# A change to a kernel

A Trainium2 kernel in Tile for eight cores. Each change is traced through the code before it is run; then its result is given, and at the end why.

## The inputs

From the reference program:

~~~python
kernel_name = 'mk_hybrid_d1_jaxref_r8_5054dd'
~~~

The reference program's inputs, by name, type and shape, before any split over the cores:

~~~text
L0_attn_a_x: bfloat16 [16, 256, 128]
L0_attn_a_Wq: bfloat16 [128, 128]
L0_attn_a_bq: bfloat16 [128]
L0_attn_a_Wk: bfloat16 [128, 128]
L0_attn_a_bk: bfloat16 [128]
L0_attn_a_Wv: bfloat16 [128, 128]
L0_attn_a_bv: bfloat16 [128]
L0_attn_b_w_tor: bfloat16 [128, 128]
L0_attn_b_b_tor: bfloat16 [128]
L0_attn_b_in_proj_w: bfloat16 [384, 128]
L0_attn_b_in_proj_b: bfloat16 [384]
L0_attn_b_out_w: bfloat16 [128, 128]
L0_attn_b_out_b: bfloat16 [128]
L0_ffn_Wr: bfloat16 [128, 8]
L0_ffn_Wg: bfloat16 [8, 128, 512]
L0_ffn_Wu: bfloat16 [8, 128, 512]
L0_ffn_Wd: bfloat16 [8, 512, 128]
~~~

## The kernel

This version passes the check below.

~~~python
from contextlib import ExitStack
import ml_dtypes
import numpy as np
import concourse.bass as bass
import concourse.tile as tile
from concourse import mybir
F32 = mybir.dt.float32
BF = mybir.dt.bfloat16
HF = mybir.dt.float16
I32 = mybir.dt.int32
A = mybir.AluOpType
ACT = mybir.ActivationFunctionType
X = mybir.AxisListType.X
EPS = 1e-5
SC8 = 1.0 / float(np.sqrt(8.0))
DSC = 1.0 / float(np.sqrt(12.0))
def input_shard_spec():
    return {"L0_attn_a_x": (None, ("core_a", "core_b"), None)}
NA = 128 + 128 + 128
NBC = 512 + 512 + 512 + 512
def _consts():
    a = np.zeros((128, NA), np.float32)
    c = np.zeros((128, NBC), np.float32)
    ring = np.zeros((16, 16), np.float32)
    for i in range(16):
        ring[i, i] += 1.0
        ring[i, (i + 1) % 16] += 1.0
        ring[i, (i - 1) % 16] += 1.0
    seq = np.repeat(np.arange(16), 2)
    pos = np.tile(np.arange(2), 16)
    bias = np.where(pos[:, None] == pos[None, :], ring[seq][:, seq], -30000.0)
    for p in range(128):
        j = (p // 8) % 4
        a[p, 32 * j : 32 * j + 32] = 1.0
        c[p, 1024 + 32 * (p // 8) : 1024 + 32 * (p // 8) + 32] = 1.0
    a[0:32, 128:256] = np.tile(bias.T, (1, 4))
    a[:, 256:384] = np.eye(128)
    for t in range(4):
        for q in range(32):
            for b2 in range(2):
                c[32 * t + q, 1536 + 128 * (q // 8) + 64 * b2 + 16 * t + 8 * b2 + q % 8] = 1.0
    for p in range(128):
        n = p % 32
        if n < 8:
            t, b2 = divmod(n, 2)
            c[p, 128 * t + 64 * b2 : 128 * t + 64 * b2 + 64] = 1.0
    for jh in range(4):
        for i in range(4):
            o = 512 + 128 * jh + 32 * i
            c[0:32, o : o + 32] = np.eye(32)
            c[32 + 4 * jh + i, o : o + 32] = 1.0
    return a.astype(np.float16), c.astype(np.float16)
POOL_E = ()
EP = 3
LAG = 4
def kernel(tc, ins, outs):
    nc = tc.nc
    P = {k[3:]: v for k, v in ins.items()}
    x = P["attn_a_x"]
    out = outs[0]
    v, s, g, pe = nc.vector, nc.scalar, nc.gpsimd, nc.tensor
    with ExitStack() as es:
        cp = es.enter_context(tc.tile_pool(name="const", bufs=1))
        wk = es.enter_context(tc.tile_pool(name="work", bufs=2))
        ps = es.enter_context(tc.tile_pool(name="psum", bufs=1, space=bass.MemoryType.PSUM))
        NB = {"g": 3, "u": 2, "y": 1, "a0": 1, "a1": 1}
        def bank(tag, dt=F32):
            return ps.tile([128, 512 if dt == F32 else 1024], dt, name="b" + tag, tag=tag, bufs=NB[tag])
        def T(shape, dt=HF, name=None, pool=cp, **k):
            return pool.tile(shape, dt, name=name, **k)
        s.preload_act_table_set("natural_log_exp_and_others")
        xk = T([128, 8, 128], BF, name="xk")
        xr = x.rearrange("b p c -> (b p) c").rearrange("(t r) c -> r t c", r=128)
        nc.sync.dma_start(out=xk[:, 0:4], in_=xr[:, 0:4])
        nc.scalar.dma_start(out=xk[:, 4:8], in_=xr[:, 4:8])
        ca_np, cb_np = _consts()
        ca_d = nc.inline_tensor(ca_np, name="ca_in")
        cb_d = nc.inline_tensor(cb_np, name="cb_in")
        ca = T([128, NA], name="ca")
        cbt = T([128, NBC], name="cbt")
        nc.sync.dma_start(out=ca[:], in_=ca_d[:, :])
        mask4, mask16 = ca[:, 0:128], cbt[:, 1024:1536]
        BMT, I, IP = ca[:, 128:256], ca[:, 256:384], cbt[:, 1536:2048]
        SelA, KM = cbt[:, 0:512], cbt[:, 512:1024]
        pid = nc.partition_id(engines=[mybir.EngineType.PE, mybir.EngineType.SP])
        hb = pid % 2
        wq = T([128, 128], BF, name="wq")
        wkk = T([128, 128], BF, name="wkk")
        wv = T([128, 128], BF, name="wv")
        bq = T([128, 1], BF, name="bq")
        bv = T([128, 128], BF, name="bv")
        nc.scalar.dma_start(out=wq[:], in_=P["attn_a_Wq"][:, :])
        nc.scalar.dma_start(out=bq[:], in_=P["attn_a_bq"].rearrange("(a b) -> a b", b=1))
        nc.scalar.dma_start(out=wkk[:], in_=P["attn_a_Wk"][:, :])
        nc.scalar.dma_start(out=wv[:], in_=P["attn_a_Wv"][:, :])
        nc.sync.dma_start(out=cbt[:], in_=cb_d[:, :])
        nc.sync.dma_start(out=bv[:], in_=P["attn_a_bv"].rearrange("(a b) -> a b", a=1).to_broadcast((128, 128)))
        xo = T([128, 4, 128], BF, name="xo")
        for q in range(4):
            nc.sync.dma_start(out=xo[:, q, :], in_=x[:, bass.ds(hb * 32 + 8 * q, 8), :])
        wr = T([128, 8], BF, name="wr")
        nc.sync.dma_start(out=wr[:], in_=P["ffn_Wr"][:, :])
        Wg = T([128, 8, 512], BF, name="Wg")
        Wu = T([128, 8, 512], BF, name="Wu")
        Wd = T([128, 8, 4, 128], BF, name="Wd")
        for e in range(0, 8, 2):
            nc.sync.dma_start(out=Wg[:, e : e + 2, :], in_=P["ffn_Wg"][e : e + 2].rearrange("e c h -> c e h"))
            nc.sync.dma_start(out=Wu[:, e : e + 2, :], in_=P["ffn_Wu"][e : e + 2].rearrange("e c h -> c e h"))
            nc.sync.dma_start(out=Wd[:, e : e + 2], in_=P["ffn_Wd"][e : e + 2].rearrange("e (p i) c -> p e i c", i=4))
        wtor = T([128, 128], BF, name="wtor")
        win = T([128, 3, 128], BF, name="win")
        wout = T([128, 128], BF, name="wout")
        btor = T([128, 1], BF, name="btor")
        bin_ = T([128, 3], BF, name="bin_")
        bout = T([128, 128], BF, name="bout")
        nc.sync.dma_start(out=wtor[:], in_=P["attn_b_w_tor"][:, :])
        nc.sync.dma_start(out=win[:], in_=P["attn_b_in_proj_w"].rearrange("(a p) e -> p a e", p=128))
        nc.sync.dma_start(out=wout[:], in_=P["attn_b_out_w"][:, :])
        nc.sync.dma_start(out=btor[:], in_=P["attn_b_b_tor"].rearrange("(a b) -> a b", b=1))
        nc.sync.dma_start(out=bin_[:], in_=P["attn_b_in_proj_b"].rearrange("(a p) -> p a", p=128))
        nc.sync.dma_start(out=bout[:], in_=P["attn_b_out_b"].rearrange("(a b) -> a b", a=1).to_broadcast((128, 128)))
        MAGIC = float(0x5F3759DF - (1 << 22))
        mhalf = T([128, 1], F32, name="mhalf")
        g.memset(mhalf[:], -0.5)
        epst = T([128, 1], F32, name="epst")
        g.memset(epst[:], EPS)
        def ln_ops(xin, xn, n, nm, act=(), on_act=False):
            st = T([128, n, 6], F32, name="st" + nm)
            mv = T([128, n, 2], F32, name="mv" + nm)
            rs = T([128, n], F32, name="rs" + nm)
            hx = T([128, n], F32, name="hx" + nm)
            y = rs[:]
            stats = [lambda t=t: v.bn_stats(st[:, t, :], xin[:, t, :]) for t in range(n)]
            stats += [lambda t=t: v.bn_aggr(mv[:, t, :], st[:, t, :]) for t in range(n)]
            if on_act:
                root = [
                    lambda: s.activation(hx[:], mv[:, :, 1], ACT.Ln, bias=epst[:]),
                    lambda: s.activation(y, hx[:], ACT.Exp, scale=-0.5),
                ]
            elif n == 1:
                root = [
                    lambda: g.tensor_scalar(hx[:], mv[:, :, 1], EPS, None, A.add),
                    lambda: g.tensor_tensor(y, hx[:], mhalf[:], A.pow),
                ]
            norm = []
            if act:
                nb = T([128, n], F32, name="nb" + nm)
                root.append(lambda: v.scalar_tensor_tensor(nb[:], mv[:, :, 0], -1.0, y, A.mult, A.mult))
            for t in range(n):
                if t in act:
                    norm.append(lambda t=t: s.activation(xn[:, t, :], xin[:, t, :], ACT.Identity, bias=nb[:, t : t + 1], scale=rs[:, t : t + 1]))
                else:
                    norm.append(lambda t=t: v.tensor_scalar(xn[:, t, :], xin[:, t, :], mv[:, t, 0:1], rs[:, t : t + 1], A.subtract, A.mult))
            return stats, root, norm
        def emit(ops):
            for op in ops:
                op()
        def layernorm(xin, xn, n, nm, act=()):
            for ops in ln_ops(xin, xn, n, nm, act):
                emit(ops)
        xn = T([128, 8, 128], name="xna")
        xnT = T([128, 16, 64], name="xnTa")
        xnTf = xnT[:].rearrange("p b q -> p (b q)")
        kT = T([128, 16, 64], name="kTa")
        vz = T([128, 8, 2, 16, 9], name="vza")
        mA = [T([128, 4, 32], name="mA%d" % h) for h in range(2)]
        for h in range(2):
            g.memset(mA[h][:], 0.0)
        g.memset(vz[:].rearrange("p a b c d -> p (a b c d)"), 0.0)
        for b2 in range(2):
            g.memset(vz[64 * b2 : 64 * b2 + 64, :, b2, :, 8:9], 1.0)
        ENG = mybir.EngineType
        ms = ExitStack()
        ms.enter_context(tc.manual_schedule(engines={ENG.PE, ENG.Activation, ENG.DVE}))
        L = [ln_ops(xk[:, 4 * h : 4 * h + 4], xn[:, 4 * h : 4 * h + 4], 4, "k%d" % h, act=((1, 3), (3,))[h], on_act=True) for h in range(2)]
        def transposes(h):
            pt = bank("a%d" % h, HF)
            for t in range(4):
                pe.transpose(pt[:, 128 * t : 128 * t + 128], xn[:, 4 * h + t, :], I)
            return pt
        bqf = T([128, 1], F32, name="bqf")
        g.tensor_scalar(bqf[:], bq[:], SC8, None, A.mult)
        qT = T([128, 16, 32], name="qTa")
        Qa = T([128, 16, 4, 32], name="Qa")
        def xnt(h, pt):
            s.copy(xnTf[:, 512 * h : 512 * h + 256], pt[:, 0:256])
            v.tensor_copy(xnTf[:, 512 * h + 256 : 512 * h + 512], pt[:, 256:512])
        def keys(h):
            pk = bank("gu"[h])
            pe.matmul(pk[:], lhsT=wkk[:], rhs=xnTf[:, 512 * h : 512 * h + 512], start=True, stop=True)
            return pk
        def keysl(h, pk):
            s.copy(kT[:].rearrange("p b q -> p (b q)")[:, 512 * h : 512 * h + 512], pk[:])
        def queries(h):
            pq = bank("u")
            B = slice(8 * h, 8 * h + 8)
            pe.matmul(pq[:, 0:256].rearrange("p (b q) -> p b q", b=8), lhsT=wq[:], rhs=xnT[:, B, bass.ds(hb * 32, 32)], start=True, stop=True)
            s.activation(qT[:, B].rearrange("p a c -> p (a c)"), pq[:, 0:256], ACT.Identity, bias=bqf[:], scale=SC8)
        def masked(h):
            B = slice(8 * h, 8 * h + 8)
            v.tensor_tensor(Qa[:, B], qT[:, B].rearrange("p b (a q) -> p b a q", a=1).broadcast_to((128, 8, 4, 32)),
                            mask4.rearrange("p (a j q) -> p a j q", a=1, j=4).broadcast_to((128, 8, 4, 32)), A.mult)
        def values(h):
            pv = bank(("y", "a1")[h])
            for t in range(4):
                pe.matmul(pv[:, 128 * t : 128 * t + 128], lhsT=xnTf[:, 128 * (4 * h + t) : 128 * (4 * h + t) + 128], rhs=wv[:], start=True, stop=True)
            for b2 in range(2):
                s.copy(vz[64 * b2 : 64 * b2 + 64, 4 * h : 4 * h + 4, b2, :, 0:8],
                       pv[64 * b2 : 64 * b2 + 64, :].rearrange("p (t h d) -> p t h d", t=4, d=8))
        emit(L[0][0])
        emit(L[0][1][:2])
        emit(L[1][0][:3])
        emit(L[0][1][2:])
        emit(L[0][2])
        emit(L[1][0][3:])
        emit(L[1][1][:2])
        pt0 = transposes(0)
        xnt(0, pt0)
        emit(L[1][1][2:])
        pk0 = keys(0)
        queries(0)
        emit(L[1][2])
        keysl(0, pk0)
        pt1 = transposes(1)
        masked(0)
        xnt(1, pt1)
        pk1 = keys(1)
        queries(1)
        keysl(1, pk1)
        TG = (("a0", "g", "g", "g"), ("u", "u", "y", "a1"))
        AT = [T([128, 4, 4, 4, 32], name="ATa%d" % h) for h in range(2)]
        oa = [T([128, 2, 128], name="oa%d" % h) for h in range(2)]
        def rows(r):
            return slice(32 * r, 32 * r + 32)
        def scores(h):
            S = [bank(TG[h][r]) for r in range(4)]
            for b, r in [(b, r) for rr in ((0, 1), (2, 3)) for b in range(8) for r in rr]:
                if True:
                    pe.matmul(S[r][:, 64 * b : 64 * b + 64], lhsT=Qa[rows(r), 8 * h + b].rearrange("p j q -> p (j q)"),
                              rhs=kT[rows(r), 8 * h + b, :], start=True, stop=True, tile_position=(32 * r, 0))
            return S
        def maxima(h, S):
            for r in range(4):
                v.tensor_reduce(mA[h][:, r, 0:8], S[r][:].rearrange("p (b k) -> p b k", k=64), X, A.max, negate=True)
        mTs = [T([128, 128], name="mTa%d" % h) for h in range(2)]
        def probs_max(h):
            pt = bank(TG[h][0], HF)
            pe.transpose(pt[:, 0:128], mA[h][:].rearrange("p a b -> p (a b)"), I)
            s.copy(mTs[h][:], pt[:, 0:128])
        def probs(h):
            mT = mTs[h]
            S2 = [bank(TG[h][r]) for r in (1, 2, 3, 0)]
            for t in range(4):
                for r in range(4):
                    pe.matmul(S2[r][:, 128 * t : 128 * t + 128], lhsT=SelA[rows(r), 128 * t : 128 * t + 128], rhs=mT[rows(r), :],
                              start=(t == 0), stop=False, tile_position=(32 * r, 0), skip_group_check=True)
            for t in range(4):
                for b2 in range(2):
                    for r in range(4):
                        b = 8 * h + 2 * t + b2
                        pe.matmul(S2[r][64 * b2 : 64 * b2 + 64, 128 * t : 128 * t + 128], lhsT=kT[rows(r), b, :],
                                  rhs=Qa[rows(r), b].rearrange("p j q -> p (j q)"),
                                  start=False, stop=True, tile_position=(32 * r, 64 * b2), skip_group_check=True)
            for r in range(4):
                s.activation(AT[h][:, r].rearrange("p t j q -> p (t j q)"), S2[r][:], ACT.Exp)
        def mix(h):
            O = bank(TG[h][1])
            Ov = O[:, 0:288].rearrange("p (b h d) -> p b h d", b=2, d=9)
            for hh in range(16):
                for t in range(4):
                    pe.matmul(Ov[32 * t : 32 * t + 32, :, hh, :], lhsT=AT[h][:, hh // 4, t, hh % 4, :], rhs=vz[:, 4 * h + t, :, hh, :],
                              start=True, stop=True, tile_position=(0, 32 * t))
            rc = T([128, 2, 16, 1], F32, name="rc%d" % h)
            v.reciprocal(rc[:], Ov[:, :, :, 8:9])
            v.tensor_tensor(oa[h][:].rearrange("p b (h d) -> p b h d", d=8), Ov[:, :, :, 0:8], rc[:].broadcast_to((128, 2, 16, 8)), A.mult)
        xbv = T([128, 4, 128], F32, name="xbv")
        g.tensor_tensor(xbv[:], xo[:], bv[:].rearrange("p (a c) -> p a c", a=1).broadcast_to((128, 4, 128)), A.add)
        S0 = scores(0)
        masked(1)
        values(0)
        values(1)
        maxima(0, S0)
        S1 = scores(1)
        maxima(1, S1)
        probs_max(0)
        probs(0)
        probs_max(1)
        probs(1)
        mix(0)
        mix(1)
        px = bank("a0")
        for qt in range(4):
            for h in range(2):
                for b2 in range(2):
                    pe.matmul(px[64 * h : 64 * h + 64, 128 * qt : 128 * qt + 128], lhsT=IP[:, 128 * qt + 64 * b2 : 128 * qt + 64 * b2 + 64],
                              rhs=oa[h][:, b2, :], start=(b2 == 0 and qt == 0), stop=(b2 == 1), tile_position=(0, 64 * h), skip_group_check=True)
        x1 = [T([128, 1, 128], F32, name="x1%d" % q) for q in range(4)]
        def resid(q):
            v.tensor_tensor(x1[q][:, 0, :], px[:, 128 * q : 128 * q + 128], xbv[:, q, :], A.add)
        resid(0)
        wT = T([128, 3, 128], BF, name="wT")
        woT = T([128, 128], BF, name="woT")
        WB = T([128, 3, 128], name="WB")
        bB = T([128, 1], F32, name="bB")
        bvB = T([128, 1], BF, name="bvB")
        boB = T([128, 128], F32, name="boB")
        bBs = T([128, 1], F32, name="bBs")
        xTz = [T([128, 4, 160], name="xTz%d" % i) for i in range(2)]
        vzb = [T([128, 4, 16, 9], name="vzb%d" % i) for i in range(2)]
        mB = [T([128, 128], name="mB%d" % i) for i in range(2)]
        MT = [T([128, 128], name="MT%d" % i) for i in range(2)]
        nbank = [0]
        def abank(dt=F32):
            nbank[0] ^= 1
            return bank("a%d" % nbank[0], dt)
        def prep_memsets():
            for i in range(2):
                g.memset(xTz[i][:].rearrange("p a b -> p (a b)"), 0.0)
                g.memset(vzb[i][:].rearrange("p a b c -> p (a b c)"), 0.0)
                for k in range(4):
                    g.memset(vzb[i][32 * k : 32 * k + 32, k, :, 8:9], 1.0)
                g.memset(mB[i][:], 0.0)
                g.tensor_copy(MT[i][:], BMT)
            g.tensor_copy(Ib[:], I)
        Ib = T([128, 128], BF, name="Ib")
        def prep_b():
            st = {}
            def s0():
                pt = st["pt"] = abank(BF)
                for i in range(3):
                    pe.transpose(pt[:, 128 * i : 128 * i + 128], win[:, i, :], Ib[:])
                pe.transpose(pt[:, 384:512], wout[:], Ib[:])
            def s0l():
                s.copy(wT[:].rearrange("p a b -> p (a b)"), st["pt"][:, 0:384])
                s.copy(woT[:], st["pt"][:, 384:512])
            def s1():
                pc = st["pc"] = abank()
                pe.matmul(pc[:, 0:384], lhsT=wtor[:], rhs=wT[:].rearrange("p a b -> p (a b)"), start=True, stop=True)
                for i in range(2):
                    pe.matmul(pc[:, 384 + i : 385 + i], lhsT=wT[:, 2 * i, :], rhs=btor[:], start=True, stop=True, skip_group_check=True)
            def s1l():
                pc = st["pc"]
                s.copy(WB[:].rearrange("p a b -> p (a b)"), pc[:, 0:384])
                v.tensor_tensor(bB[:], pc[:, 384:385], bin_[:, 0:1], A.add)
                v.tensor_tensor(bvB[:], pc[:, 385:386], bin_[:, 2:3], A.add)
                v.tensor_scalar(bBs[:], bB[:], SC8, None, A.mult)
            def s2():
                po = st["po"] = abank()
                pe.matmul(po[:, 0:128], lhsT=bvB[:].broadcast_to((128, 128)), rhs=woT[:], start=True, stop=True)
            def s2l():
                v.tensor_tensor(boB[:], st["po"][:, 0:128], bout[:], A.add)
            return [(s0, s0l), (s1, s1l), (s2, s2l)]
        R = {}
        def route(nm, xin, skip=0):
            st = {}
            xn = T([128, 1, 128], name="xnf" + nm)
            stats, root, norm = ln_ops(xin, xn, 1, nm, on_act=nm == "f0")
            xT = T([128, 128], name="xT" + nm)
            top = T([128, 8], F32, name="top" + nm)
            d = T([128, 1], F32, name="d" + nm)
            th = T([128, 1], F32, name="th" + nm)
            g2 = T([128, 8], F32, name="g2" + nm)
            g1 = T([128, 8], F32, name="g1" + nm)
            cb = T([128, 8], F32, name="cb" + nm)
            cbh = T([128, 8], name="cbh" + nm)
            xc = T([128, 8, 128], name="xc" + nm)
            cbs = T([128, 8, 128], name="cbs" + nm)
            R[nm] = (xT, xc, cb)
            def tr():
                st["pt"] = abank(HF)
                pe.transpose(st["pt"][:, 0:128], xn[:, 0, :], I)
            def trl():
                v.tensor_copy(xT[:], st["pt"][:, 0:128])
            def lg():
                st["pl"] = abank()
                pe.matmul(st["pl"][:, 0:8], lhsT=xT[:], rhs=wr[:], start=True, stop=True)
            def lgl():
                l = st["pl"][:, 0:8]
                v.max(top[:], l)
                v.tensor_tensor(d[:], top[:, 0:1], top[:, 1:2], A.subtract)
                v.tensor_scalar(g2[:], l, top[:, 1:2], 0.5 * DSC, A.is_ge, A.mult)
                v.tensor_scalar(g1[:], l, top[:, 0:1], DSC, A.is_ge, A.mult)
            def tn():
                s.activation(th[:], d[:], ACT.Tanh, scale=0.5)
                v.tensor_tensor(g1[:], g1[:], g2[:], A.subtract)
            def tnl():
                v.scalar_tensor_tensor(cb[:], g1[:], th[:], g2[:], A.mult, A.add)
                v.tensor_copy(cbh[:], cb[:])
            def bc(e0, e1):
                def f():
                    pcb = st["pcb"] = abank()
                    for e in range(e0, e1):
                        pe.matmul(pcb[:, 128 * (e - e0) : 128 * (e - e0) + 128], lhsT=cbh[:, e : e + 1].broadcast_to((128, 128)), rhs=I, start=True, stop=True)
                def l():
                    s.copy(cbs[:, e0:e1, :].rearrange("p a b -> p (a b)"), st["pcb"][:, 0 : 128 * (e1 - e0)])
                return f, l
            def wx(e0, e1):
                def f():
                    for e in range(e0, e1, 2):
                        n = min(2, e1 - e)
                        g.tensor_tensor(xc[:, e : e + n, :], cbs[:, e : e + n, :], xT[:].rearrange("p (a c) -> p a c", a=1).broadcast_to((128, n, 128)), A.mult)
                return f
            def nop():
                pass
            m = min(skip + 4, 8)
            b1, b2 = bc(skip, m), bc(m, 8)
            return [
                (lambda: emit(stats), lambda: emit(root)),
                (nop, lambda: emit(norm)),
                (tr, trl),
                (lg, lgl),
                (tn, tnl),
                b1,
                (wx(skip, m), nop),
                (nop, nop),
                b2,
                (wx(m, 8), nop),
            ]
        order = ["f0", "f1", "f2", "f3", "g0", "g1", "g2", "g3"]
        xin, xout = {}, {}
        for q in range(4):
            xin["f%d" % q] = x1[q]
            x2q = T([128, 1, 128], F32, name="x2%d" % q)
            x3q = T([128, 1, 128], F32, name="x3%d" % q)
            xout["f%d" % q] = x2q[:, 0, :]
            xin["g%d" % q] = x3q
        x2 = [xout["f%d" % q] for q in range(4)]
        x4a = T([128, 3, 128], BF, name="x4a")
        x4b = T([128, 1, 128], BF, name="x4b")
        for q in range(4):
            xout["g%d" % q] = x4a[:, q, :] if q < 3 else x4b[:, 0, :]
        pg, pu, sgs, hhs, uss, ys = {}, {}, {}, {}, {}, {}
        def pool_mult(K):
            return K < 56 and K % 8 in POOL_E
        def gate(K):
            nm, e = order[K // 8], K % 8
            pg[K] = bank("g")
            for c in range(4):
                pe.matmul(pg[K][:, 128 * c : 128 * c + 128], lhsT=Wg[:, e, c::4], rhs=R[nm][0][:], start=True, stop=True)
        def up(K):
            nm, e = order[K // 8], K % 8
            pu[K] = bank("u")
            rhs = R[nm][0][:] if K < EP else R[nm][1][:, e, :]
            for c in range(4):
                pe.matmul(pu[K][:, 128 * c : 128 * c + 128], lhsT=Wu[:, e, c::4], rhs=rhs, start=True, stop=True)
        def silu(K):
            sgs[K] = T([128, 512], BF, name="sg", pool=wk, bufs=4)
            s.activation(sgs[K][:], pg.pop(K)[:], ACT.Silu)
        def ucopy(K):
            if pool_mult(K):
                uss[K] = T([128, 512], BF, name="us", pool=wk, bufs=3)
                s.copy(uss[K][:], pu.pop(K)[:])
        def mult(K):
            hhs[K] = T([128, 4, 128], BF, name="hh", pool=wk, bufs=7)
            hf = hhs[K][:].rearrange("p a b -> p (a b)")
            if pool_mult(K):
                g.tensor_tensor(hf, sgs.pop(K)[:], uss.pop(K)[:], A.mult)
            else:
                v.tensor_tensor(hf, sgs.pop(K)[:], pu.pop(K)[:], A.mult)
        def down(K):
            b, e = K // 8, K % 8
            if e == 0:
                ys[b] = bank("y")
            h = hhs.pop(K)
            o = 128 * (e + 1) if K < EP else 0
            for c in range(4):
                pe.matmul(ys[b][:, o : o + 128], lhsT=h[:, c, :], rhs=Wd[:, e, c, :], start=(e == 0 and c == 0),
                          stop=(c == 3 and (K < EP or e == 7)), skip_group_check=True)
        def fin(b):
            nm = order[b]
            y = ys.pop(b)
            base = xin[nm][:, 0, :]
            if b == 0:
                acc = T([128, 128], F32, name="acc")
                for k in range(EP):
                    v.scalar_tensor_tensor(acc[:], y[:, 128 * (k + 1) : 128 * (k + 2)], R[nm][2][:, k : k + 1], acc[:] if k else base, A.mult, A.add)
                base = acc[:]
            v.tensor_tensor(xout[nm], y[:, 0:128], base, A.add)
        def attn_b(q):
            nm = "b%d" % q
            st = {}
            x2q = x2[q]
            xn = T([128, 1, 128], name="xnb" + nm)
            stats, root, norm = ln_ops(x2q.rearrange("p (a c) -> p a c", a=1), xn, 1, nm)
            xz, vb, m, mt = xTz[q % 2], vzb[q % 2], mB[q % 2], MT[q % 2]
            xd = xz[:, :, 0:32]
            xzf = xz[:].rearrange("p a b -> p (a b)")
            x2b = T([128, 128], F32, name="x2b" + nm)
            qTb = T([128, 4, 32], name="qTb" + nm)
            kTb = T([128, 4, 32], name="kTb" + nm)
            Q = T([128, 4, 16, 32], name="Qb" + nm)
            ATb = T([128, 16, 32], name="ATb" + nm)
            rc = T([128, 16, 1], F32, name="rcb" + nm)
            on = T([128, 128], name="on" + nm)
            oT = T([128, 16, 4, 2], name="oT" + nm)
            def tr():
                st["pt"] = abank(HF)
                pe.transpose(st["pt"][:, 0:128], xn[:, 0, :], I)
                g.tensor_tensor(x2b[:], x2q, boB[:], A.add)
            def trl():
                s.copy(xd.rearrange("p a (b w) -> p a b w", w=2), st["pt"][:, 0:128].rearrange("p (b a w) -> p a b w", b=16, w=2))
            def qk():
                pk = st["pk"] = abank()
                pkv = pk[:, 0:256].rearrange("p (w a k) -> p w a k", w=2, a=4)
                pe.matmul(pkv[:, 0], lhsT=WB[:, 0, :], rhs=xd, start=True, stop=True)
                pe.matmul(pkv[:, 1], lhsT=WB[:, 1, :], rhs=xd, start=True, stop=True)
            def qkl():
                s.activation(qTb[:].rearrange("p a b -> p (a b)"), st["pk"][:, 0:128], ACT.Identity, scale=SC8, bias=bBs[:])
                s.copy(kTb[:].rearrange("p a b -> p (a b)"), st["pk"][:, 128:256])
            def vals():
                for a in range(0, 4, 2):
                    v.tensor_tensor(Q[:, a : a + 2],
                                    qTb[:, a : a + 2].rearrange("p a (h q) -> p a h q", h=1).broadcast_to((128, 2, 16, 32)),
                                    mask16.rearrange("p (a h q) -> p a h q", a=1, h=16).broadcast_to((128, 2, 16, 32)), A.mult)
                pv = st["pv"] = abank()
                for i in range(4):
                    pe.matmul(pv[:, 128 * i : 128 * i + 128], lhsT=xzf[:, 128 * i : 128 * i + 128], rhs=WB[:, 2, :], start=True, stop=True)
            def valsl():
                s.copy(vb[:, :, :, 0:8], st["pv"][:].rearrange("p (i h d) -> p i h d", i=4, d=8))
            def sc():
                S = st["S"] = abank()
                Sv = S[:].rearrange("p (g a k) -> p g a k", g=4, a=4)
                pe.matmul(S[:].rearrange("p (g k) -> p g k", k=32), lhsT=BMT,
                          rhs=I[:, 0:32].rearrange("p (a k) -> p a k", a=1).broadcast_to((128, 16, 32)), start=True, stop=False, skip_group_check=True)
                for a in range(4):
                    for j in range(4):
                        pe.matmul(Sv[:, j, a, :], lhsT=Q[:, a, 4 * j : 4 * j + 4, :].rearrange("p j q -> p (j q)"), rhs=kTb[:, a, :],
                                  start=False, stop=True, skip_group_check=True)
            def scl():
                v.tensor_reduce(m[:, 32:48], st["S"][:].rearrange("p (b k) -> p b k", k=32), X, A.max, negate=True)
            def mx():
                st["pt"] = abank(HF)
                pe.transpose(st["pt"][:, 0:128], m[:], I)
            def mxl():
                v.tensor_copy(mt[32:48, :], st["pt"][32:48, 0:128])
            def s2():
                S2 = st["S2"] = abank()
                for j in range(4):
                    pe.matmul(S2[:, 128 * j : 128 * j + 128], lhsT=KM[:, 128 * j : 128 * j + 128], rhs=mt[:], start=(j == 0), stop=False, skip_group_check=True)
                for i in range(4):
                    pe.matmul(S2[32 * i : 32 * i + 32, :], lhsT=kTb[:, i, :], rhs=Q[:, i].rearrange("p h q -> p (h q)"),
                              start=False, stop=True, tile_position=(0, 32 * i), skip_group_check=True)
            def s2l():
                s.activation(ATb[:].rearrange("p h q -> p (h q)"), st["S2"][:], ACT.Exp)
            def av():
                O = st["O"] = abank()
                for hh in range(16):
                    for i in range(4):
                        pe.matmul(O[32 * i : 32 * i + 32, 9 * hh : 9 * hh + 9], lhsT=ATb[:, hh, :], rhs=vb[:, i, hh, :],
                                  start=True, stop=True, tile_position=(0, 32 * i))
            def nrm():
                Ov = st["O"][:, 0:144].rearrange("p (h d) -> p h d", d=9)
                v.reciprocal(rc[:], Ov[:, :, 8:9])
                v.tensor_tensor(on[:].rearrange("p (h d) -> p h d", d=8), Ov[:, :, 0:8], rc[:].broadcast_to((128, 16, 8)), A.mult)
            def to():
                st["pt"] = abank(HF)
                pe.transpose(st["pt"][:, 0:128], on[:], I)
            def tol():
                s.copy(oT[:], st["pt"][:, 0:128].rearrange("p (a b w) -> p b a w", a=4, w=2))
            def op():
                st["py"] = abank()
                pe.matmul(st["py"][:, 0:128], lhsT=oT[:].rearrange("p b a w -> p (b a w)"), rhs=woT[:], start=True, stop=True)
            def opl():
                v.tensor_tensor(xin["g%d" % q][:, 0, :], st["py"][:, 0:128], x2b[:], A.add)
            def nop():
                pass
            return [
                (lambda: emit(stats), lambda: emit(root)),
                (nop, lambda: emit(norm)),
                (tr, trl),
                (qk, qkl),
                (vals, valsl),
                (sc, scl),
                (mx, mxl),
                (s2, s2l),
                (nop, av),
                (nrm, nop),
                (to, tol),
                (op, opl),
            ]
        dp = es.enter_context(tc.tile_pool(name="dram", bufs=1, space=bass.MemoryType.DRAM))
        ov = out.rearrange("b (R a q) c -> a R b (q c)", R=8, a=4)
        def send(q0, n, x4):
            every = dp.tile([8, n, 128, 128], BF, name="every%d" % q0)
            with tc.collective(replica_groups=[list(range(8))], shared_outs=[every[:]], sems=1) as cc:
                (recv,) = cc.sems
                cc.remote_dma_broadcast_einops(every[:], x4[:], remote_sem=recv, repeat="R p n f -> S R n p f")
                cc.wait_inc(recv, 16, acquire=[every[:]])
            for k in range(n):
                nc.sync.dma_start(out=ov[q0 + k], in_=every[:, k].rearrange("R (b q) c -> R b (q c)", b=16))
        plan = {}
        def at(step, stages):
            for i, stg in enumerate(stages):
                plan.setdefault(step + i, []).append(stg)
        r = route("f0", x1[0], EP)
        for i, (early, late) in enumerate(r[:4]):
            early()
            late()
            if i < 3:
                resid(i + 1)
        ms.close()
        ms.enter_context(tc.manual_schedule(engines={ENG.PE, ENG.Activation, ENG.DVE, ENG.Pool}))
        at(-1, r[4:])
        at(0, route("f1", x1[1]))
        at(4, route("f2", x1[2]))
        at(8, route("f3", x1[3]))
        at(10, prep_b())
        for q in range(4):
            at(8 * q + 8 + LAG, attn_b(q) + route("g%d" % q, xin["g%d" % q]))
        prep_memsets()
        for K in range(-1, 64 + LAG + 1):
            if K - LAG >= 8 and (K - LAG) % 8 == 0:
                fin((K - LAG) // 8 - 1)
                if K - LAG == 56:
                    send(0, 3, x4a)
            stages = plan.get(K, [])
            if K + 1 < 64:
                gate(K + 1)
            if 0 <= K < 64:
                silu(K)
                up(K)
            if 0 <= K - 1 < 64:
                ucopy(K - 1)
                mult(K - 1)
            for early, _ in stages:
                early()
            if 0 <= K - LAG < 64:
                down(K - LAG)
            for _, late in stages:
                late()
        ms.close()
        send(3, 1, x4b)
~~~

## The check

Each version is built for the chip and then run in the instruction-level simulator with its race detector on. The run must end, and the outputs must be finite and agree with the reference within bounds. A version can fail by a data race, a semaphore race, a deadlock, NaN or inf, wrong values, a read of memory that it has not written, or a refusal by the build. The simulator fills memory that was never written with NaN and refuses most reads of bytes that still belong to an earlier tile. Tile gives a tile its slot at its first write; tiles of one tag take their slots in the order in which the code first writes them, while other ready work may be reordered; a deadlock over slots is found when the kernel is built.

## Change 1, to the kernel above

~~~diff
--- before.py
+++ after.py
@@ -172,7 +172,7 @@
         ENG = mybir.EngineType
         ms = ExitStack()
         ms.enter_context(tc.manual_schedule(engines={ENG.PE, ENG.Activation, ENG.DVE}))
-        L = [ln_ops(xk[:, 4 * h : 4 * h + 4], xn[:, 4 * h : 4 * h + 4], 4, "k%d" % h, act=((1, 3), (3,))[h], on_act=True) for h in range(2)]
+        L = [ln_ops(xk[:, 4 * h : 4 * h + 4], xn[:, 4 * h : 4 * h + 4], 4, "k%d" % h, act=((1, 3), ())[h], on_act=True) for h in range(2)]
         def transposes(h):
             pt = bank("a%d" % h, HF)
             for t in range(4):
@@ -183,14 +183,13 @@
         qT = T([128, 16, 32], name="qTa")
         Qa = T([128, 16, 4, 32], name="Qa")
         def xnt(h, pt):
-            s.copy(xnTf[:, 512 * h : 512 * h + 256], pt[:, 0:256])
-            v.tensor_copy(xnTf[:, 512 * h + 256 : 512 * h + 512], pt[:, 256:512])
+            s.copy(xnTf[:, 512 * h : 512 * h + 512], pt[:, 0:512])
         def keys(h):
             pk = bank("gu"[h])
             pe.matmul(pk[:], lhsT=wkk[:], rhs=xnTf[:, 512 * h : 512 * h + 512], start=True, stop=True)
             return pk
         def keysl(h, pk):
-            s.copy(kT[:].rearrange("p b q -> p (b q)")[:, 512 * h : 512 * h + 512], pk[:])
+            (v.tensor_copy, s.copy)[h](kT[:].rearrange("p b q -> p (b q)")[:, 512 * h : 512 * h + 512], pk[:])
         def queries(h):
             pq = bank("u")
             B = slice(8 * h, 8 * h + 8)
@@ -217,16 +216,13 @@
         pt0 = transposes(0)
         xnt(0, pt0)
         emit(L[1][1][2:])
+        emit(L[1][2])
         pk0 = keys(0)
         queries(0)
-        emit(L[1][2])
         keysl(0, pk0)
         pt1 = transposes(1)
         masked(0)
         xnt(1, pt1)
-        pk1 = keys(1)
-        queries(1)
-        keysl(1, pk1)
         TG = (("a0", "g", "g", "g"), ("u", "u", "y", "a1"))
         AT = [T([128, 4, 4, 4, 32], name="ATa%d" % h) for h in range(2)]
         oa = [T([128, 2, 128], name="oa%d" % h) for h in range(2)]
@@ -239,14 +235,14 @@
                     pe.matmul(S[r][:, 64 * b : 64 * b + 64], lhsT=Qa[rows(r), 8 * h + b].rearrange("p j q -> p (j q)"),
                               rhs=kT[rows(r), 8 * h + b, :], start=True, stop=True, tile_position=(32 * r, 0))
             return S
-        def maxima(h, S):
-            for r in range(4):
+        def maxima(h, S, rr=range(4)):
+            for r in rr:
                 v.tensor_reduce(mA[h][:, r, 0:8], S[r][:].rearrange("p (b k) -> p b k", k=64), X, A.max, negate=True)
         mTs = [T([128, 128], name="mTa%d" % h) for h in range(2)]
         def probs_max(h):
             pt = bank(TG[h][0], HF)
             pe.transpose(pt[:, 0:128], mA[h][:].rearrange("p a b -> p (a b)"), I)
-            s.copy(mTs[h][:], pt[:, 0:128])
+            (s.copy, v.tensor_copy)[h](mTs[h][:], pt[:, 0:128])
         def probs(h):
             mT = mTs[h]
             S2 = [bank(TG[h][r]) for r in (1, 2, 3, 0)]
@@ -276,10 +272,14 @@
         xbv = T([128, 4, 128], F32, name="xbv")
         g.tensor_tensor(xbv[:], xo[:], bv[:].rearrange("p (a c) -> p a c", a=1).broadcast_to((128, 4, 128)), A.add)
         S0 = scores(0)
+        maxima(0, S0, (0, 1))
+        pk1 = keys(1)
+        queries(1)
+        keysl(1, pk1)
         masked(1)
+        maxima(0, S0, (2, 3))
         values(0)
         values(1)
-        maxima(0, S0)
         S1 = scores(1)
         maxima(1, S1)
         probs_max(0)
@@ -288,15 +288,15 @@
         probs(1)
         mix(0)
         mix(1)
-        px = bank("a0")
-        for qt in range(4):
-            for h in range(2):
+        px = [bank("a0"), bank("y")]
+        for h in range(2):
+            for qt in range(4):
                 for b2 in range(2):
-                    pe.matmul(px[64 * h : 64 * h + 64, 128 * qt : 128 * qt + 128], lhsT=IP[:, 128 * qt + 64 * b2 : 128 * qt + 64 * b2 + 64],
-                              rhs=oa[h][:, b2, :], start=(b2 == 0 and qt == 0), stop=(b2 == 1), tile_position=(0, 64 * h), skip_group_check=True)
+                    pe.matmul(px[qt > 0][64 * h : 64 * h + 64, 128 * qt : 128 * qt + 128], lhsT=IP[:, 128 * qt + 64 * b2 : 128 * qt + 64 * b2 + 64],
+                              rhs=oa[h][:, b2, :], start=(b2 == 0 and qt < 2), stop=(b2 == 1), tile_position=(0, 64 * h), skip_group_check=True)
         x1 = [T([128, 1, 128], F32, name="x1%d" % q) for q in range(4)]
         def resid(q):
-            v.tensor_tensor(x1[q][:, 0, :], px[:, 128 * q : 128 * q + 128], xbv[:, q, :], A.add)
+            v.tensor_tensor(x1[q][:, 0, :], px[q > 0][:, 128 * q : 128 * q + 128], xbv[:, q, :], A.add)
         resid(0)
         wT = T([128, 3, 128], BF, name="wT")
         woT = T([128, 128], BF, name="woT")
@@ -596,6 +596,8 @@
         for i, (early, late) in enumerate(r[:4]):
             early()
             late()
+            if i == 0:
+                s.preload_act_table_set("silu_and_others")
             if i < 3:
                 resid(i + 1)
         ms.close()
~~~

### Trace

1. Hunks in order.
 - L: `act=((1, 3), ())[h]`, so half 1 has no ACT normalisation and no `nb` tile.
 - `xnt`: one 512-column `s.copy` replaces a split between ACT and DVE (tags a0, a1; buffer `xnTa`).
 - `keysl`: half 0 moves to `v.tensor_copy` (tag g, buffer `kTa`).
 - The half-1 norms move ahead of `keys(0)`. `keys(1)`, `queries(1)` and `keysl(1)` move behind `scores(0)` (tag u).
 - `maxima` takes a list of rows and is called in two pieces for half 0.
 - `probs_max(1)` copies on DVE.
 - `px` becomes two banks, a0 and y, with the h loop outermost and start at `qt < 2`.
 - A second `preload_act_table_set`, named "silu_and_others", is added in the prologue.

2. Empty `act` for half 1. Does any closure still need `nb`? `if act:` is false for `()`, so `root` holds only the Ln and Exp lambdas and `emit(L[1][1][2:])` runs an empty list. `t in act` is false for t = 0..3, so all four norms take the `v.tensor_scalar` arm, with `mv` and `rs`. `rs` is written by the ACT Exp in `emit(L[1][1][:2])`, printed earlier. No unbound name is reached.

3. Early order under manual scheduling.
 - PE: transposes(0), keys(0), queries(0), transposes(1), scores(0).
 - ACT: half-1 Ln and Exp, the `xnt(0)` copy, the queries(0) activation, the `xnt(1)` copy.
 - DVE: half-1 norms, `keysl(0)`, `masked(0)`, maxima rows 0 and 1.
 Could the norms before `keysl(0)` close a cycle? They wait only for DVE statistics and for the ACT Exp, which precedes the `xnt(0)` copy and needs no PE result from this stretch. `keysl(0)` waits for keys(0), which waits for the ACT copy of pt0. transposes(1) waits for the norms. Every wait points back.

4. Coverage of `xnTf`. `s.copy(xnTf[:, 512 * h : 512 * h + 512], pt[:, 0:512])`: h=0 covers 0..511 and h=1 covers 512..1023. The four transposes write pt columns 0..511. The source is fp16 in PSUM, and ScalarE may read PSUM at any dtype. All 1024 columns are written before values(1) reads up to 1023.

5. `keysl(0)` on DVE: `(v.tensor_copy, s.copy)[h]` takes destination then source. It has one PSUM input, fp32, and an fp16 SBUF output. It is legal for VectorE, and kT columns 0..511 precede scores(0), which reads `kT[rows(r), b]` for b 0..7.

6. Slots of tag u, two of them. pq0 takes slot 1. pk1 (`bank("gu"[1])`) is now first written after scores(0) and takes slot 2. pq1 takes slot 1, freed by the queries(0) activation. S1[0] and S1[1] then need both: pk1 is freed by `keysl(1)`, an ACT copy, and pq1 by its activation. Both come ahead of scores(1) and depend only on earlier PE work.

7. Tags a0 and g for scores(0): a0 held pt0, freed by `xnt(0)`. The g slots are two fresh ones and pk0's, freed by `keysl(0)` on DVE, which stands before maxima. Does DVE wait for scores while scores waits for DVE? `keysl(0)` and `masked(0)` come first in DVE order, so scores(0) can run.

8. The split maxima. Matmuls for r 0 and 1 over all b come first, then r 2 and 3. `maxima(0, S0, (0, 1))` reads two banks already finished while PE writes two others; different banks do not collide. Next on DVE comes `masked(1)`, which waits for the queries(1) activation. PE reaches queries(1) after scores(0) and keys(1), with free u slots, and ACT has no earlier item that waits for the later maxima. Then `maxima(0, S0, (2, 3))` runs. All of `mA[0][:, 0..3, 0:8]` is filled before `probs_max(0)` transposes it.

9. values and scores(1). values(0) first uses y; values(1) takes a1, freed by the `xnt(1)` copy. Both need `xnTf` and `wv` only. scores(1) takes u, u, y, a1 after the `vz` copies on ACT. Its `Qa` half 1 comes from `masked(1)` and its `kT` half 1 from `keysl(1)`; both are still written before the read, under the same names.

10. probs_max(1) on DVE: tag u, slot of S1[0], freed by `maxima(1, S1)`. probs(1) takes u (S1[1]), y, a1, then u (the pt slot). The last needs the DVE copy, which follows maxima(1) and precedes the mix(0) reciprocal. PE reaches probs(1) before mix(0), so is the copy behind something blocked? No; the copy is earlier than the reciprocal on DVE. The read is fp16 PSUM into fp16 SBUF.

11. `px = [bank("a0"), bank("y")]`. a0 last held S2[3] of probs(0); y held S2[1] of probs(1); both are freed by Exp. Flags for h=0:
 - qt=0, b2=0: start on a0, columns 0..127, partitions 0..63; b2=1 adds.
 - qt=1, b2=0: start on y, columns 128..255, clearing the bank's bits on quadrants 0 and 1.
 - qt=2, b2=0: no start, bits clear, so it overwrites columns 256..383; b2=1 adds. qt=3 goes alike to column 511.
 h=1 repeats this on partitions 64..127. Does its start wipe half 0? The Trainium skill's PSUM page states that first_mm clears only the bank over the quadrants written, and 64 columns at partition 64 are quadrants 2 and 3. Half 0 is also complete by then. No stale bits are met.

12. Reads of px. `px[q > 0][:, 128 * q : ...]`: q=0 reads a0 0..127; q=1..3 read y 128..511, the written columns. `resid(0)` may overlap PE writes to y, another bank. Columns 0..127 of y are never read.

13. Later users. The first `abank()` is a1 (`nbank[0] ^= 1`), for tr; lg takes a0 after resid(0). y is next wanted by `down(0)` at K=4. Readers resid(1..3) are emitted in the prologue at i=0, 1, 2, before the main loop, so the single y slot is released. No cycle arises.

14. The preload after `r[0]`. That stage's root contains Ln and Exp for f0, so the Silu set is asked for once they are issued on ACT. Does a later Exp in `s2l` read the wrong table? The Trainium skill's ScalarE page says a back-end pass puts a load before every activation that needs one. The baseline already alternates Silu, Tanh and Exp. Whether "silu_and_others" is an accepted name is not shown by the printed lines; the call has the same form as the existing one.

15. Forecast. No fault was found. The riskiest new access is the accumulation of qt 2 and 3 in bank y without their own start. It is closed by `start=(b2 == 0 and qt < 2)`, which clears the bits of each half's quadrants at qt=1 first. The remaining doubt is the table-set name, a build matter. The version is expected to pass.

Verdict before the run: it passes the check (chance of passing: 88 in 100).

### Result

The version passed the check.

## Why change 1 passed

A near version deadlocked:

~~~text
concourse.bass_interp.DeadlockException: Deadlock detected!
Tile ba1_674 (needed by I-675, InstMatmult from kernel.py::371) is waiting for a slot of tag 'a1' of pool 'psum' (bufs=1); all of that tag's slots are held by ba1_601.
If the tiles on a line above must be live at the same time, raise bufs= for their tag or give some of them another tag.
Core 0, ins I-676, InstTensorCopy from kernel.py::373 deadlocked waiting for instruction I-675, InstMatmult from kernel.py::371 to complete in instruction I-676
Core 0, ins I-677, InstTensorTensor from kernel.py::299 deadlocked waiting for instruction I-676, InstTensorCopy from kernel.py::373 to start in instruction I-677
[cut]
~~~

From that version to this one:

~~~diff
--- before.py
+++ after.py
@@ -289,5 +289,5 @@
         mix(0)
         mix(1)
-        px = [bank("a0"), bank("a1")]
+        px = [bank("a0"), bank("y")]
         for h in range(2):
             for qt in range(4):
~~~

The place that could most easily have broken is the bank that holds `px[1]`. Its last reader, `resid(3)`, is a DVE instruction emitted at i=2 of the prologue loop, after that trip's `early()` and `late()`. At i=2 the stage is `(tr, trl)`. `nbank[0] ^= 1` makes the first `abank()` return tag a1, which has one slot.

In the near version `px[1]` was `bank("a1")`. The transpose in `tr` needed a1, `trl` on DVE needed the transpose, and `resid(3)`, which would have freed a1, stood behind `trl` in DVE's manual order. The message agrees: `ba1_674`, needed by I-675, waits for a slot held by `ba1_601`; I-676, an InstTensorCopy, waits for I-675; I-677, an InstTensorTensor, waits for I-676 to start. The hunk header puts `mix(0)` on line 289; counted from there, line 299 is the add in `resid`, line 371 the transpose in `tr` and line 373 the copy in `trl`. The `resid` call that the loop issues right after `trl` is `resid(3)`.

`px = [bank("a0"), bank("y")]` removes the cycle. After `px[1]`, y is next taken by `down(0)` at K=4, behind all four `resid` calls. `px[0]` in a0 needs only `resid(0)`, issued before the loop; `lg` takes a0 at i=3. The old kernel's single a0 `px` was safe because `lg` comes after `resid(3)`.

The deciding rule, tags' fixed slots plus manual engine order, comes from the code and the message.

On a chip. No chip run of this version is shown, and a pass in the simulator leaves that open.

The trace in hindsight. The forecast was right. Step 13 decided it: it set `resid(1..3)` at i=0, 1, 2 against the next user of y, `down(0)` at K=4, and found the first `abank()` to be a1. It did not say that a1 for `px[1]` would have closed a cycle, and step 15 named another access, the accumulation in y, as the riskiest; the near run shows that the slot choice was the tight place. The pass settles step 14's doubt, whether "silu_and_others" is an accepted name, for the build, and the values from the flags in step 11 for the simulator.

To carry over. When a PSUM tile is moved to another single-slot tag under manual scheduling, find the next tile of that tag and check that the old tile's last reader does not stand, on its own engine, behind an instruction that needs the new tile.
